# A change to a kernel

A Trainium2 kernel in raw Bass for eight cores. Each change is traced through the code before it is run; then its result is given, and at the end why.

## The inputs

The reference program's inputs, by name, type and shape, before any split over the cores:

~~~text
x: float32 [2, 128, 256]
ctx_1024: float32 [2, 2048, 128]
L0_xattn_Wq: float32 [256, 2048]
L0_xattn_Wk: float32 [128, 2048]
L0_xattn_Wv: float32 [128, 2048]
L0_xattn_Wo: float32 [2048, 256]
L0_xattn_gq: float32 [128]
L0_xattn_gk: float32 [128]
L0_attn_w_in: float32 [256, 768]
L0_attn_b_in: float32 [768]
L0_attn_w_out: float32 [256, 256]
L0_attn_b_out: float32 [256]
L0_ffn_w1: float32 [1024, 256]
L0_ffn_b1: float32 [1024]
L0_ffn_ln_g: float32 [1024]
L0_ffn_ln_b: float32 [1024]
L0_ffn_w2: float32 [256, 1024]
L0_ffn_b2: float32 [256]
L1_xattn_Wq: float32 [256, 256]
L1_xattn_bq: float32 [256]
L1_xattn_Wk: float32 [128, 256]
L1_xattn_bk: float32 [256]
L1_xattn_Wv: float32 [128, 256]
L1_xattn_bv: float32 [256]
L1_xattn_Wkv_dca: float32 [128, 512]
L1_xattn_bkv_dca: float32 [512]
L1_xattn_qn_w: float32 [16]
L1_xattn_qn_b: float32 [16]
L1_xattn_kn_w: float32 [16]
L1_xattn_kn_b: float32 [16]
L1_xattn_kn_dca_w: float32 [16]
L1_xattn_kn_dca_b: float32 [16]
L1_xattn_Wo: float32 [256, 256]
L1_xattn_bo: float32 [256]
L1_attn_qkv: float32 [256, 768]
L1_attn_o_proj: float32 [256, 256]
L1_attn_gamma: float32 [256]
L1_attn_beta: float32 [256]
L1_ffn_router_w: float32 [16, 256]
L1_ffn_expert_bias: float32 [16]
L1_ffn_gate_proj: float32 [16, 256, 224]
L1_ffn_up_proj: float32 [16, 256, 224]
L1_ffn_down_proj: float32 [16, 224, 256]
~~~

## The kernel

This version passes the check below. Parts that the changes do not touch are left out, as marked.

~~~python
from contextlib import ExitStack
import numpy as np
import concourse.bass as bass
from concourse import mybir
F32 = mybir.dt.float32
F32R = mybir.dt.float32r
BF16 = mybir.dt.bfloat16
ALU = mybir.AluOpType
ACT = mybir.ActivationFunctionType
AX = mybir.AxisListType
P = 128
EPS = 1e-5
def build(nc, a, out):
    B, S, D = a["x"].shape
    KV = a["ctx_1024"].shape[1]
    C = a["ctx_1024"].shape[2]
    H = 16
    HD0 = a["L0_xattn_gq"].shape[0]
    NC = KV // P
    KC = D // P
    G = 4
    NG = H // G
    R = out.shape[0]
    assert S == P and C == P and HD0 == P
    ctx = ExitStack()
    with ctx:
# ... lines 27 to 30 left out
        ps = ctx.enter_context(nc.psum_tensor("ps", [P, 8, 512], F32))
        ident = sb("ident", [P, P])
# ... lines 33 to 42 left out
        KB = 1024
# ... lines 44 to 47 left out
        def at(name, offset, shape, dt=F32):
            size = int(np.prod(shape[1:])) * mybir.dt.size(dt)
            assert offset + size <= ARENA
            return nc.alloc_sbuf_tensor_at(name, shape, dt, offset=base + int(offset))
# ... lines 52 to 68 left out
        gains = sb("gains", [P, 2])
# ... lines 70 to 89 left out
        HD = D // H
        QUAD_ROWS = 32
# ... lines 92 to 106 left out
        SA_VW = HD + 2
# ... lines 108 to 142 left out
        ff_stats = sb("ff_stats", [P, B, 2, 6])
        ff_mv = sb("ff_mv", [P, B, 2])
# ... lines 145 to 153 stand in the diff
        UNITS = H // QUAD * NC
        TILE = P // HD
        KBLOCKS = H // TILE * NC // 4
        TBLOCKS = NC // 4
# ... lines 158 to 161 left out
        VW = HD + 1
# ... lines 163 to 170 left out
        xb_rk = at("xb_rk", 104 * KB, [P, TBLOCKS, P])
        xb_rk_hi = at("xb_rk_hi", 100 * KB, [P, TBLOCKS, P], F32R)
        xb_rk_lo = at("xb_rk_lo", 102 * KB, [P, TBLOCKS, P], F32R)
        xb_sq = [at("xb_sq0", 96 * KB, [P, 4, 512]), at("xb_sq1", 88 * KB, [P, 4, 512])]
# ... lines 175 to 181 stand in the diff
        xb_vec = sb("xb_vec", [P, 6, HD])
        xb_gain = sb("xb_gain", [P, 2, HD])
# ... lines 184 to 186 left out
        xb_bd = at("xb_bd", 14 * KB, [P, 2 * D])
        xb_wo = at("xb_wo", 8 * KB, [P, KC, D])
# ... lines 189 to 198 stand in the diff
        xb_o = at("xb_o", 107 * KB, [P, D])
        xb_pdT = at("xb_pdT", 108 * KB, [P, KC, S])
        xb_qfT = at("xb_qfT", 109 * KB, [P, KC, S])
        xb_oh = at("xb_oh", 110 * KB, [P, H // QUAD * S])
        xb_kd = at("xb_kd", 100 * KB, [P, 2 * D])
        xb_kdm = at("xb_kdm", 62 * KB, [P, 2 * D])
        xb_kdT = at("xb_kdT", 40 * KB, [P, KC, P])
        xb_pd = at("xb_pd", 41 * KB, [P, D])
        xb_bkv = at("xb_bkv", 42 * KB, [P, 2 * D])
# ... lines 208 to 213 left out
        def quarter(ap, r):
            return ap.rearrange("p (g r n) -> p g r n", r=4, n=P)[:, :, r, :]
        def v_heads(c):
            return xb_v[:, c:c + 2, HD - 1:HD - 1 + H * VW].rearrange("p c (h d) -> p c h d", d=VW)[:, :, :, 0:HD]
        def heads(ap):
# ... lines 219 to 225 stand in the diff
        sb_g = at("sb_g", 10 * KB, [P, 2, D])
        sb_h = at("sb_h", 64 * KB, [P, D])
        sb_hT = at("sb_hT", 65 * KB, [P, KC, S])
        sb_wT = [at("sb_wqT", 106 * KB, [P, KC, D]), at("sb_wkT", 108 * KB, [P, KC, D]), at("sb_wvT", 62 * KB, [P, KC, D])]
        SB_BANKS = (3, 2, 3, 7, 3)
        sb_qk = at("sb_qk", 188 * KB, [P, KC, D])
        sb_vo = at("sb_vo", 190 * KB, [P, KC, D])
# ... lines 233 to 238 left out
        E = a["L1_ffn_router_w"].shape[0]
        TOP = 4
        EI = a["L1_ffn_gate_proj"].shape[2]
        IC = 2
# ... lines 243 to 252 stand in the diff
        mo_s = at("mo_s", 74 * KB, [R, E])
        mo_gt = at("mo_gt", 75 * KB, [R, E, E])
        mo_eq = at("mo_eq", 76 * KB, [R, E, E])
# ... lines 256 to 267 stand in the diff
            "ctx_rest_loaded": "DMA: its other chunks",
            "wk_loaded": "DMA: Wk of the first quarter of the heads",
            "wk2_loaded": "DMA: Wk of the second quarter",
            "wq_loaded": "DMA: Wq of the first half of the heads",
# ... lines 272 to 345 left out
            "ff_silu": "ACT: their silu",
            "ff_gelu": "ACT: their gelu",
            "ff_lnvar": "DVE: mean and variance of the inner layernorm",
            "ff_lnrstd": "Pool: its 1/deviation",
# ... lines 350 to 357 stand in the diff
            "xb_bk_done": "ACT: it in SBUF, the bank is read",
            "xb_k_psum": "TensorE: a block of centred k, transposed",
            "xb_k_sq": "ACT: its squares",
            "xb_k_kept": "ACT: the block with its bias in SBUF, its bank is read",
# ... lines 362 to 369 left out
            "xb_v_done": "ACT: them in SBUF, the bank is read",
            "xb_const": "Pool: the constants around v, then the order of the experts",
            "xb_q_psum": "TensorE: q, centred",
            "xb_q_sq": "ACT: its squares",
# ... lines 374 to 388 stand in the diff
            "xb_oT_psum": "TensorE: half of the heads transposed",
            "xb_oT_done": "DVE: them in SBUF",
            "xb_last_psum": "TensorE: the next step for the last rows, in the bank that holds no sums",
            "xb_last_copied": "DVE: that result (k and q one after the other) in SBUF",
# ... lines 393 to 396 left out
            "xb_pd_exp": "ACT: the exponentials of those",
            "xb_pd_done": "DVE: their probabilities",
            "xb_od_done": "DVE: their part of the heads with v's bias, bank 1 is read",
# ... lines 400 to 405 stand in the diff
            "sb_dve": "DVE: its next result",
            "mo_w_loaded": "DMA: the experts' gates and ups, five of the eight long ahead",
            "mo_down_loaded": "DMA: the experts' downs",
# ... lines 409 to 422 left out
        M = {name: sem(name) for name in semaphores}
        block = ctx.enter_context(nc.Block())
        @block.sync
        def _(sp):
            def load_context(first, last, loaded):
                sp.dma_start(ctx_nat[:, first:last, 0:C],
                             a["ctx_1024"][0].rearrange("(p c) d -> p c d", c=NC)[:, first:last, :]).then_inc(M[loaded], 16)
            half = H * HD0 // 2
            w_q = a["L0_xattn_Wq"].rearrange("(k p) n -> p k n", p=P)
            load_context(0, 4, "ctx_loaded")
            sp.dma_start(wk[:, 0:half // 2], a["L0_xattn_Wk"][:, 0:half // 2]).then_inc(M["wk_loaded"], 16)
            sp.dma_start(wk[:, half // 2:half], a["L0_xattn_Wk"][:, half // 2:half]).then_inc(M["wk2_loaded"], 16)
            sp.dma_start(x_sb[:, :, :], a["x"].rearrange("b s d -> s b d")).then_inc(M["x_loaded"], 16)
            sp.dma_start(wk[:, half:], a["L0_xattn_Wk"][:, half:]).then_inc(M["sa_w_loaded"], 16)
            load_context(4, NC, "ctx_rest_loaded")
            sp.dma_start(wq[:, :, 0:half], w_q[:, :, 0:half]).then_inc(M["wq_loaded"], 16)
            sp.dma_start(wq[:, :, half:], w_q[:, :, half:]).then_inc(M["wq2_loaded"], 16)
            sp.dma_start(causal[:, :], a["causal"]).then_inc(M["small_loaded"], 16)
            sp.dma_start(gains[:, 0:1], a["L0_xattn_gq"].rearrange("(p o) -> p o", o=1)).then_inc(M["small_loaded"], 16)
            sp.dma_start(gains[:, 1:2], a["L0_xattn_gk"].rearrange("(p o) -> p o", o=1)).then_inc(M["small_loaded"], 16)
# ... lines 443 to 447 left out
            def expert_weights(t, name, k):
                sp.dma_start(t[k][:, :, :, :].rearrange("p e k i -> p e (k i)"),
                             a[name][k * QUADS:(k + 1) * QUADS].rearrange("e (p k) i -> p e (k i)", k=KC)).then_inc(M["mo_w_loaded"], 16)
# ... lines 451 to 457 left out
            for j, name in enumerate(("qn_w", "qn_b", "kn_w", "kn_b", "kn_dca_w", "kn_dca_b")):
                sp.dma_start(xb_vec[:, j, :], a["L1_xattn_" + name].rearrange("(o n) -> o n", o=1).to_broadcast([P, HD])).then_inc(M["xb_wkv_loaded"], 16)
            sp.dma_start(xb_bq[:, :], a["L1_xattn_bq"].rearrange("(o n) -> o n", o=1).to_broadcast([P, D])).then_inc(M["xb_wkv_loaded"], 16)
            sp.dma_start(w_in[:, :, :], a["L0_attn_w_in"].rearrange("(k p) n -> p k n", p=P)).then_inc(M["sa_w_loaded"], 16)
            for j in range(KC):
                for q in range(P // QUAD_ROWS):
                    first = q % 2 * 2 * QUAD_ROWS + j * QUAD_ROWS
                    sp.dma_start(w_out[first:first + QUAD_ROWS, q // 2, :],
                                 a["L0_attn_w_out"][j * P + q * QUAD_ROWS:j * P + (q + 1) * QUAD_ROWS, :]).then_inc(M["sa_w_loaded"], 16)
# ... lines 467 to 477 left out
            for t, name in ((b1_all, "L0_ffn_b1"), (lng_all, "L0_ffn_ln_g"), (lnb_all, "L0_ffn_ln_b"), (b2_all, "L0_ffn_b2")):
                sp.dma_start(t[:, :], a[name].rearrange("(o n) -> o n", o=1).to_broadcast([P, a[name].shape[0]])).then_inc(M["ffb_loaded"], 16)
# ... lines 480 to 482 left out
            sp.dma_start_transpose(w2qT[:, :, :, :].rearrange("p o k n -> p (o k) n"), w2q[:, :, :].rearrange("p o i -> p (o i)")).then_inc(M["wqT_loaded"], 16)
# ... lines 484 to 506 stand in the diff
            sp.dma_start(xb_bd[:, :], a["L1_xattn_bkv_dca"].rearrange("(o n) -> o n", o=1).to_broadcast([P, 2 * D])).then_inc(last, 16)
            sp.dma_start(xb_wo[:, :, :], a["L1_xattn_Wo"].rearrange("(k p) n -> p k n", p=P)).then_inc(last, 16)
            sp.wait_ge(M["x_updated"], 3)
            sp.dma_start(xb_yd[:, :], a["ctx_1024"][0, KV - DCA:KV, :]).then_inc(last, 16)
            sp.dma_start(xb_wo_row[:, :], a["L1_xattn_bo"].rearrange("(o n) -> o n", o=1)).then_inc(last, 16)
            sp.dma_start(mo_bias[:, :], a["L1_ffn_expert_bias"].rearrange("(o n) -> o n", o=1).to_broadcast([P, E])).then_inc(M["mo_r_loaded"], 16)
# ... lines 513 to 531 stand in the diff
        @block.gpsimd
        def _(pool):
            links = [0]
            def chained(ins):
                links[0] += 1
                ins.then_inc(M["pool_chain"], 1)
                pool.wait_ge(M["pool_chain"], links[0])
# ... lines 539 to 547 left out
            for q in range(P // R):
                pool.tensor_copy(mo_sum[q * R:(q + 1) * R, :], ident[q * R:(q + 1) * R, q * R:(q + 1) * R]).then_inc(M["const_made"], 1)
# ... lines 550 to 578 left out
            for g in range(TBLOCKS):
                rows = head_rows[g * QUAD_ROWS:(g + 1) * QUAD_ROWS, :]
# ... lines 581 to 600 left out
                pool.tensor_tensor(quarter(xb_klo[b // 4][:, :], r), quarter(xb_k[b // 4][:, :], r), quarter(xb_khi[b // 4][:, :], r).bitcast(F32), ALU.subtract).then_inc(M["xb_k_low"], 1)
# ... lines 602 to 629 left out
        def _(act):
# ... lines 631 to 782 left out
            for b in range(B):
                act.wait_ge(M["ff_normed"], b + 1)
# ... lines 785 to 790 left out
            for b in range(B):
                for g in range(2):
                    act.wait_ge(M["ff_qT_psum"], 2 + 2 * b + g)
                    act.activation(ff_qT2[:, 4 * g:4 * g + 4, b * S:(b + 1) * S], ps[:, 4 + 2 * b + g, :], ACT.Copy).then_inc(M["ff_qT_done"], 1)
# ... lines 795 to 802 left out
            act.activation(xb_s32[:, 2, 0:H], xb_s32[:, 1, 0:H], ACT.Sqrt, scale=1.0 / HD, bias=eps2[:, 0:1]).then_inc(M["xb_q_sqrt"], 1)
# ... lines 804 to 817 stand in the diff
                    act.wait_ge(M["xb_pv_done"], m // 2 - PBUFS + 1)
                bank = SCORE_BANKS[m // 2 % 3]
                act.activation(xb_p[m // 2 % PBUFS][:, :, :], ps[:, bank:bank + 2, :], ACT.Exp, bias=xb_shift[:, 0:1]).then_inc(M["xb_p_done"], 1)
                if m == LAST_EXP:
                    act.wait_ge(M["xb_sd_centred"], 1)
                    act.activation(xb_pd[:, :], xb_pd[:, :], ACT.Exp, scale=SC).then_inc(M["xb_pd_exp"], 1)
            act.wait_ge(M["mo_psum"], 1)
            act.activation(mo_rT[:, :, :], ps[:, 2, 0:KC * E].rearrange("p (k e) -> p k e", k=KC), ACT.Copy).then_inc(M["mo_act"], 1)
            act.wait_ge(M["sb_psum"], 1)
            act.activation(sb_hT[:, :, :], ps[:, 0, 0:KC * S].rearrange("p (k s) -> p k s", k=KC), ACT.Copy).then_inc(M["sb_act"], 1)
            act.wait_ge(M["sb_psum"], 2)
            act.activation(sb_gT[:, :], ps[:, 1, 0:KC * R], ACT.Copy).then_inc(M["sb_act"], 1)
            act.wait_ge(M["sb_dve"], 2)
            act.activation(sb_s[:, :], sb_s[:, :], ACT.Exp, scale=float(D) ** -0.5, bias=sb_m[:, 1:2], accum_out=sb_m[:, 2:3]).then_inc(M["sb_act"], 1)
            act.wait_ge(M["sb_psum"], 4)
            act.activation(sb_pT[:, :], ps[:, 5, 0:R], ACT.Copy).then_inc(M["sb_act"], 1)
            act.wait_ge(M["sb_psum"], 5)
            act.activation(sb_oT[:, :, :], ps[:, 6, 0:KC * R].rearrange("p (k r) -> p k r", k=KC), ACT.Copy).then_inc(M["sb_act"], 1)
            act.wait_ge(M["xT_psum"], 4)
            act.activation(mo_xnT[:, :, :], ps[:, 0, 0:KC * R].rearrange("p (k r) -> p k r", k=KC), ACT.Copy).then_inc(M["mo_act"], 1)
            act.wait_ge(M["mo_centred"], 1)
            act.activation(mo_s[:, :], mo_s[:, :], ACT.Exp, accum_out=mo_m[:, 1:2]).then_inc(M["mo_act"], 1)
            def silu(k):
                act.wait_ge(M["mo_gu_psum"], k + 1)
                act.activation(mo_sg[:, k, :], ps[:, 3 + k, 0:EI], ACT.Silu).then_inc(M["mo_silu"], 1)
            def product_copy(k):
# ... lines 844 to 846 left out
                act.activation(mo_aT[:, k % 2, :, :], ps[0:IP, 1 - k % 2, 0:IC * P].rearrange("p (i n) -> p i n", i=IC), ACT.Copy).then_inc(M["mo_aT_done"], 1)
# ... lines 848 to 854 left out
        def _(dve):
            links = [0]
            def chained(ins):
                links[0] += 1
                ins.then_inc(M["dve_chain"], 1)
                dve.wait_ge(M["dve_chain"], links[0])
# ... lines 861 to 1097 left out
            for b in range(B):
                dve.wait_ge(M["ff_h_psum"], b + 1)
# ... lines 1100 to 1104 left out
            for b in range(B):
# ... lines 1106 to 1112 left out
                dve.scalar_tensor_tensor(out=ff_h2[:, b, :], in0=ff_h2[:, b, :], scalar=ff_rstd[:, b:b + 1], in1=lnb_all[:, :], op0=ALU.mult, op1=ALU.add).then_inc(M["ff_normed"], 1)
            dve.wait_ge(M["ff_normed"], B)
# ... lines 1115 to 1123 left out
            vec = lambda t, j, n=H: t[:, j, :].unsqueeze(1).to_broadcast([P, n, HD])
            dve.wait_ge(M["xb_q_sq"], 1)
            dve.tensor_reduce(xb_s32[:, 1, 0:H], heads(xb_t[:, :]), AX.X, ALU.add).then_inc(M["xb_q_ss"], 1)
            dve.wait_ge(M["xb_q_sqrt"], 1)
# ... lines 1128 to 1148 stand in the diff
            def last_rows(stage):
                if stage == 0:
                    dve.wait_ge(M["xb_last_psum"], 1)
                    dve.tensor_copy(xb_ydT[:, :, :], ps[:, 1, 0:DCA].unsqueeze(1).to_broadcast([P, 8, DCA])).then_inc(M["xb_last_copied"], 1)
                elif stage == 1:
                    dve.wait_ge(M["xb_last_psum"], 2)
                    chained(dve.tensor_tensor(xb_kd[:, :], ps[:, 1, :], xb_bd[:, :], ALU.add))
                    k, k2 = xb_kd[:, 0:D], xb_qk[:, :]
                    head_means(xb_d32[:, 0, :], heads(k), H)
                    chained(dve.tensor_tensor(heads(k), heads(k), per_head(xb_d32[:, 0, :], H), ALU.subtract))
                    chained(dve.tensor_tensor(k2, k, k, ALU.mult))
                    dve.tensor_reduce(xb_d32[:, 1, :], heads(k2), AX.X, ALU.add).then_inc(M["xb_kd_ss"], 1)
                elif stage == 5:
                    dve.wait_ge(M["xb_kd_rstd"], 1)
                    k = heads(xb_kd[:, 0:D])
                    chained(dve.tensor_tensor(k, k, per_head(xb_d32[:, 3, :], H), ALU.mult))
                    chained(dve.tensor_tensor(k, k, vec(xb_vec, 4), ALU.mult))
                    chained(dve.tensor_tensor(k, k, vec(xb_vec, 5), ALU.add))
                    dve.tensor_tensor(xb_kdm[:, :].rearrange("p (v h d) -> p v h d", h=8, d=HD), xb_kd[:, :].rearrange("p (v h d) -> p v h d", h=8, d=HD),
# ... lines 1168 to 1178 stand in the diff
                    dve.wait_ge(M["xb_pd_exp"], 1)
                    chained(dve.tensor_reduce(xb_d32[:, 1, :], pd, AX.X, ALU.add))
                    chained(dve.reciprocal(xb_d32[:, 2, :], xb_d32[:, 1, :]))
# ... lines 1182 to 1199 stand in the diff
            def joined(kc):
                r = slice(kc * P, (kc + 1) * P)
                dve.wait_ge(M["xb_od_done"], 1)
# ... lines 1203 to 1225 stand in the diff
                dve.wait_ge(M["y_psum"], 3 * B + b + 1)
                dve.tensor_tensor(x_sb[:, b, :], x_sb[:, b, :], ps[:, 3 + b, 0:D], ALU.add).then_inc(M["x_updated"], 1)
# ... lines 1228 to 1246 left out
            dve.wait_ge(M["mo_r_loaded"], 32)
# ... lines 1248 to 1250 left out
            dve.tensor_scalar(mo_s[:, :], mo_s[:, :], mo_m[:, 0:1], None, ALU.subtract).then_inc(M["mo_centred"], 1)
# ... lines 1252 to 1255 left out
            other = mo_s[:, :].unsqueeze(1).to_broadcast([R, E, E])
# ... lines 1257 to 1277 left out
        def _(pe):
# ... lines 1279 to 1342 left out
            def warm_up(n, bank=7):
                for _ in range(n):
                    pe.matmul(ps[:, bank, :], warm[:, :], warm[:, :].unsqueeze(1).to_broadcast([P, 4, P]), start=True, stop=True)
            def scores(i):
# ... lines 1347 to 1356 left out
                for t in range(2):
                    c = b * NC + 2 * c2 + t
                    bank = score_bank(i) + t
# ... lines 1360 to 1396 left out
            def weighted_sums(i):
# ... lines 1398 to 1404 left out
                for t in range(2):
                    c = b * NC + 2 * c2 + t
                    for h in range(G):
                        at = ps[:, 4 + 2 * (j % 2) + h // 2, (h % 2) * (C + 2):(h % 2) * (C + 2) + C + 1]
                        first = c2 == 0 and t == 0
# ... lines 1410 to 1489 left out
            def v_block(u):
# ... lines 1491 to 1494 left out
                for c in (2 * u, 2 * u + 1):
                    dst = ps[:, u % 2, c % 2 * D:(c % 2 + 1) * D]
# ... lines 1497 to 1515 left out
            for j in range(KC):
                pe.wait_ge(M["sa_qkT"], j + 1)
                pe.wait_ge(M["sa_km_done"], j + 1)
                for q in range(4):
                    rows = slice(q * QUAD_ROWS, (q + 1) * QUAD_ROWS)
# ... lines 1521 to 1535 left out
            for g in range(4):
                pe.wait_ge(M["sa_pT_done"], g + 1)
                for t in range(4):
                    first = (8 * (t // 2) + 2 * g + t % 2) * SA_VW
# ... lines 1540 to 1611 left out
            pe.wait_ge(M["sb_w_done"], 2)
# ... lines 1613 to 1617 left out
            pe.wait_ge(M["xb_k_norm"], KBLOCKS)
# ... lines 1619 to 1624 left out
            pe.wait_ge(M["sb_w_done"], 3)
# ... lines 1626 to 1629 left out
            last.then_inc(M["xb_q_psum"], 1)
# ... lines 1631 to 1686 stand in the diff
                    last = pe.matmul(ps[:, 1, :], xb_ydT[:, :, :].rearrange("p r k -> p (r k)"), xb_wd[:, :], start=True, stop=True)
# ... lines 1688 to 1739 stand in the diff
            output_part(1).then_inc(M["y_psum"], 1)
            pe.wait_ge(M["mo_r_loaded"], 32)
# ... lines 1742 to 1762 left out
            pe.transpose(ps[:, 5, 0:R], sb_s[:, :], ident[0:R, 0:R]).then_inc(M["sb_psum"], 1)
# ... lines 1764 to 1821 left out
def kernel(**inputs):
# ... lines 1823 to 1826 left out
    B, S, D = x.shape
    share = CORES // B
    rows = S // share
    nc = bacc.Bacc("TRN2", target_bir_lowering=False, num_devices=CORES)
    in_maps = []
    for core in range(CORES):
        b, first = core // share, core % share * rows
# ... lines 1834 to 1844 left out
~~~

## The check

Each version is built for the chip and then run in the instruction-level simulator with its race detector on. The run must end, and the outputs must be finite and agree with the reference within bounds. A version can fail by a data race, a semaphore race, a deadlock, NaN or inf, wrong values, a read of memory that it has not written, or a refusal by the build. The simulator fills memory that was never written with NaN and refuses most reads of bytes that still belong to an earlier tile.

## Change 1, to the kernel above

~~~diff
--- before.py
+++ after.py
@@ -145,9 +145,7 @@
         ff_rstd = sb("ff_rstd", [P, B])
         DCA = 16
         assert DCA == NC and B == 1
-        PAIRS = H // 2
         W = 3 * HD
-        PW = 2 * W
         EPS2 = 1e-6
         SC = float(HD) ** -0.5
         QUAD = 4
@@ -175,7 +173,6 @@
         xb_khi = [at("xb_khi0", 64 * KB, [P, NC * P], F32R), at("xb_khi1", 32 * KB, [P, NC * P], F32R)]
         xb_k = [at("xb_k0", 72 * KB, [P, NC * P]), at("xb_k1", 112 * KB, [P, NC * P])]
         xb_klo = [at("xb_klo0", 72 * KB, [P, NC * P], F32R), at("xb_klo1", 112 * KB, [P, NC * P], F32R)]
-        xb_kT = [at(f"xb_kT{n}", o * KB, [PW, NC * P], F32R) for n, o in enumerate((156, 164, 172, 180, 24, 64, 72, 88))]
         xb_v = at("xb_v", 44 * KB, [P, NC, HD + H * VW])
         xb_wq = at("xb_wq", 24 * KB, [P, KC, D])
         xb_bq = sb("xb_bq", [P, D])
@@ -189,10 +186,9 @@
         xb_wo_row = at("xb_wo_row", 103 * KB, [1, D])
         xb_p = [at(f"xb_p{i}", o * KB, [P, 2, QUAD * S]) for i, o in enumerate((0, 4, 96))]
         PBUFS = len(xb_p)
-        xb_qT2 = at("xb_qT2", 80 * KB, [PW, PAIRS, 2 * S], F32R)
+        xb_qhi = at("xb_qhi", 80 * KB, [P, 2, 2, S], F32R)
+        xb_qlo = at("xb_qlo", 82 * KB, [P, 2, 2, S], F32R)
         pair_mask = sb("pair_mask", [P, 2])
-        QT_BANKS = ((6, 0, 2), (7, 2, 4), (2, 4, 8))
-        xb_qn = at("xb_qn", 98 * KB, [P, PAIRS, 3, 2 * HD], F32R)
         xb_q = at("xb_q", 104 * KB, [P, D])
         xb_t = at("xb_t", 105 * KB, [P, D])
         xb_qk = at("xb_qk", 106 * KB, [P, D])
@@ -219,7 +215,8 @@
             return ap.rearrange("p (h d) -> p h d", d=HD)
         SCORE_BANKS = (4, 6, 2)
         BATCH = 4
-        LAST_BATCHES = {8: 0, 12: 1, 28: 6, 32: 8, 40: 11, 44: 12}
+        LAST_BATCHES = {8: 0, 12: 1, 24: 6, 28: 8, 44: 11, 48: 12}
+        HALF_UNITS = UNITS // 2
         LAST_EXP = 36
         sb_w = at("sb_w", 16 * KB, [P, KC, 3 * D])
         sb_wo = at("sb_wo", 22 * KB, [P, KC, D])
@@ -243,10 +240,10 @@
         IP = EI // IC
         QUADS = P // R
         GROUPS = E // QUADS
-        mo_gate = [at(f"mo_gate{k}", o * KB, [P, QUADS, KC, EI]) for k, o in enumerate((120, 134, 148, 33))]
-        mo_up = [at(f"mo_up{k}", o * KB, [P, QUADS, KC, EI]) for k, o in enumerate((127, 141, 112, 16))]
+        mo_gate = [at(f"mo_gate{k}", o * KB, [P, QUADS, KC, EI]) for k, o in enumerate((120, 134, 148, 88))]
+        mo_up = [at(f"mo_up{k}", o * KB, [P, QUADS, KC, EI]) for k, o in enumerate((127, 141, 24, 16))]
         mo_down = at("mo_down", 156 * KB, [IP, E, IC, D])
-        mo_r = at("mo_r", 119 * KB, [E, D])
+        mo_r = at("mo_r", 31 * KB, [E, D])
         mo_bias = at("mo_bias", 102.75 * KB, [P, E])
         mo_first = at("mo_first", 155 * KB, [P, E, E])
         mo_rT = at("mo_rT", 72 * KB, [P, KC, E])
@@ -256,12 +253,12 @@
         mo_rank = at("mo_rank", 77 * KB, [R, E])
         mo_sg = at("mo_sg", 78 * KB, [P, GROUPS, EI])
         mo_a = at("mo_a", 82 * KB, [P, GROUPS, EI])
-        mo_aT = at("mo_aT", 24 * KB, [IP, 2, IC, P])
-        mo_y = at("mo_y", 26 * KB, [P, D])
+        mo_aT = at("mo_aT", 67 * KB, [IP, 2, IC, P])
+        mo_y = at("mo_y", 70.5 * KB, [P, D])
         mo_m = sb("mo_m", [R, 3])
         mo_w = sb("mo_w", [P, GROUPS])
         mo_sum = sb("mo_sum", [P, R])
-        mo_xnT = at("mo_xnT", 27 * KB, [P, KC, R])
+        mo_xnT = at("mo_xnT", 71.5 * KB, [P, KC, R])
         semaphores = {
             "x_loaded": "DMA: x",
             "ctx_loaded": "DMA: the context's first four chunks",
@@ -350,8 +347,6 @@
             "ff_normed": "DVE: a sequence through the inner layernorm",
             "xb_wkv_loaded": "DMA: the second cross attention's weights of k and v, its gains and q's bias, then its weights of q",
             "xb_d_loaded": "DMA: the last rows, their weights, the output's and the biases of k and v everywhere",
-            "xb_kT0_loaded": "DMA: the first eight heads' k in stacked rows",
-            "xb_kT1_loaded": "DMA: the other heads' k in stacked rows",
             "xb_w_split": "DVE: the weights of k (centred) and v in high and low parts, then k's bias centred",
             "xb_q_ready": "DVE: q's gains times k's and the shift of the scores, then Wq and bq centred",
             "xb_bk_psum": "TensorE: k's bias in a column",
@@ -374,15 +369,13 @@
             "xb_q_ss": "DVE: their sums",
             "xb_q_sqrt": "ACT: the deviations",
             "xb_q_done": "DVE: q with its gains, for the last rows",
-            "xb_qk_high": "DVE: high part of q times k's gains",
-            "xb_qk_high2": "ACT: that part once more",
-            "xb_qk_low": "DVE: its low part",
-            "xb_qT_psum": "TensorE: pairs of heads of the stacked q transposed, in banks 6, 7 and 2",
-            "xb_qT_upper": "ACT: the first heads of those pairs in SBUF, by bank 6, 7, 2",
-            "xb_qT_lower": "DVE: their second heads in SBUF, by bank 7, 6, 2",
-            "xb_s_psum": "TensorE: two units' scores",
+            "xb_qk_done": "DVE: q times k's gains",
+            "xb_qT_psum": "TensorE: it transposed, eight heads in a bank's quarter",
+            "xb_qT_high": "DVE: eight heads' high part, even and odd heads apart",
+            "xb_qT_low": "DVE: their low part",
+            "xb_s_psum": "TensorE: four heads' scores with two chunks",
             "xb_p_done": "ACT: their exponentials, the banks are read",
-            "xb_pv_done": "TensorE: the units' sums, xb_p is read",
+            "xb_pv_done": "TensorE: their sums, xb_p is read",
             "xb_oh_done": "DVE: four heads' sums in SBUF, the bank is read",
             "xb_ohT_psum": "TensorE: them transposed",
             "xb_o_done": "DVE: four heads divided (their bank is read), or half of the heads added to the last rows' part",
@@ -400,6 +393,7 @@
             "sb_w_loaded": "DMA: the single-headed attention's weights",
             "sb_w_psum": "TensorE: Wq, Wk or Wv of it transposed, then Wq times Wk transposed, then Wv times Wo",
             "sb_w_done": "ACT, for the last one DVE: that in SBUF, its bank is read",
+            "sb_vo_done": "DVE: the single head\'s product of v and o in SBUF",
             "sb_rstd_done": "Pool: the factor of its two norms",
             "sb_psum": "TensorE: its next product",
             "sb_act": "ACT: its next result",
@@ -484,23 +478,17 @@
             sp.wait_ge(M["y_psum"], 2)
             sp.dma_start(sb_w[:, :, :], a["L1_attn_qkv"].rearrange("(k p) n -> p k n", p=P)).then_inc(M["sb_w_loaded"], 16)
             sp.dma_start(sb_wo[:, :, :], a["L1_attn_o_proj"].rearrange("(k p) n -> p k n", p=P)).then_inc(M["sb_w_loaded"], 16)
-            def stack_keys(t, loaded):
-                def quadrant(j, part, n):
-                    sp.dma_start(xb_kT[t * TILE // 2 + n][j * QUAD_ROWS:(j + 1) * QUAD_ROWS, :].bitcast(F32),
-                                 part[n * QUAD_ROWS:(n + 1) * QUAD_ROWS, :].bitcast(F32)).then_inc(loaded, 16)
-                sp.wait_ge(M["xb_k_high"], (t + 1) * TBLOCKS)
-                for j, n in ((0, 0), (2, 1), (0, 1), (2, 0), (0, 2), (2, 3), (0, 3), (2, 2)):
-                    if t == 0 and n == 2 and j == 0:
-                        sp.wait_ge(M["ff_normed"], B)
-                    quadrant(j, xb_khi[t], n)
-                sp.wait_ge(M["xb_k_low"], (t + 1) * TBLOCKS)
-                for n in (2, 0, 3, 1):
-                    quadrant(1, xb_klo[t], n)
             sp.wait_ge(M["ff_h_done"], 1)
             last = M["xb_d_loaded"]
             for j, name in enumerate(("L1_xattn_bk", "L1_xattn_bv")):
                 sp.dma_start(xb_bkv[:, j * D:(j + 1) * D], a[name].rearrange("(o n) -> o n", o=1).to_broadcast([P, D])).then_inc(last, 16)
-            stack_keys(0, M["xb_kT0_loaded"])
+            def down_weights(first, last):
+                for e in range(first, last, 4):
+                    sp.dma_start(mo_down[:, e:e + 4, :, :].rearrange("p e i n -> p e (i n)"),
+                                 a["L1_ffn_down_proj"][e:e + 4].rearrange("e (p i) n -> p e (i n)", i=IC)).then_inc(M["mo_down_loaded"], 16)
+            sp.wait_ge(M["ff_normed"], B)
+            sp.wait_ge(M["ff_h_psum"], 1)
+            down_weights(0, E // 2)
             sp.wait_ge(M["xb_v_psum"], VBLOCKS)
             sp.wait_ge(M["xb_k_psum"], KBLOCKS)
             sp.dma_start(xb_wd[:, :], a["L1_xattn_Wkv_dca"]).then_inc(last, 16)
@@ -513,19 +501,14 @@
             sp.wait_ge(M["sb_w_psum"], 1)
             for j, name in enumerate(("L1_attn_gamma", "L1_attn_beta")):
                 sp.dma_start(sb_g[:, j, :], a[name].rearrange("(o n) -> o n", o=1).to_broadcast([P, D])).then_inc(M["sb_w_loaded"], 16)
-            sp.wait_ge(M["xb_kT0_loaded"], 12 * 16)
             sp.wait_ge(M["xb_q_psum"], 1)
-            stack_keys(1, M["xb_kT1_loaded"])
             sp.wait_ge(M["sb_w_psum"], 5)
             expert_weights(mo_up, "L1_ffn_up_proj", 3)
-            sp.wait_ge(M["xb_kT1_loaded"], 12 * 16)
-            sp.dma_start(mo_r[:, :], a["L1_ffn_router_w"]).then_inc(M["mo_r_loaded"], 16)
             expert_weights(mo_up, "L1_ffn_up_proj", 2)
             expert_weights(mo_gate, "L1_ffn_gate_proj", 3)
-            sp.wait_ge(M["xb_s_psum"], UNITS // 4)
-            for e in range(0, E, 4):
-                sp.dma_start(mo_down[:, e:e + 4, :, :].rearrange("p e i n -> p e (i n)"),
-                             a["L1_ffn_down_proj"][e:e + 4].rearrange("e (p i) n -> p e (i n)", i=IC)).then_inc(M["mo_down_loaded"], 16)
+            sp.dma_start(mo_r[:, :], a["L1_ffn_router_w"]).then_inc(M["mo_r_loaded"], 16)
+            sp.wait_ge(M["xb_s_psum"], HALF_UNITS // 2)
+            down_weights(E // 2, E)
             sp.wait_ge(M["x_updated"], 6 * B)
             sp.dma_start(out, x_sb[0:R, 0, :]).then_inc(M["out_done"], 16)
             sp.wait_ge(M["out_done"], 16)
@@ -804,14 +787,6 @@
             act.activation(xb_den[:, 0:1], eps2[:, 0:1], ACT.Exp)
             single_head_copy(3)
             act.wait_ge(M["xb_q_ready"], 1)
-            act.wait_ge(M["xb_qk_high"], 1)
-            act.activation(xb_qn[:, :, 1, :], xb_qn[:, :, 0, :].bitcast(F32), ACT.Copy).then_inc(M["xb_qk_high2"], 1)
-            for g, (bank, first, last) in enumerate(QT_BANKS):
-                act.wait_ge(M["xb_qT_psum"], g + 1)
-                if g == 1:
-                    act.wait_ge(M["xb_qT_lower"], 1)
-                act.activation(xb_qT2[:, first:last, 0:S], ps[0:PW, bank, 0:(last - first) * S].rearrange("p (n s) -> p n s", s=S), ACT.Copy,
-                               scale=pair_mask[0:PW, 0:1]).then_inc(M["xb_qT_upper"], 1)
             for m in range(0, UNITS, 2):
                 act.wait_ge(M["xb_s_psum"], m // 2 + 1)
                 if m // 2 >= PBUFS:
@@ -1128,21 +1103,21 @@
             chained(dve.reciprocal(xb_s32[:, 3, 0:H], xb_s32[:, 2, 0:H]))
             chained(dve.tensor_tensor(heads(xb_q[:, :]), heads(ps[:, 1, 0:D]), per_head(xb_s32[:, 3, 0:H], H), ALU.mult))
             chained(dve.tensor_tensor(heads(xb_qk[:, :]), heads(xb_q[:, :]), vec(xb_gain, 0), ALU.mult))
-            chained(dve.tensor_tensor(heads(xb_qk[:, :]), heads(xb_qk[:, :]), vec(xb_gain, 1), ALU.add))
-            by_pair = xb_qk[:, :].rearrange("p (n i) -> p n i", i=2 * HD)
-            dve.tensor_copy(xb_qn[:, :, 0, :], by_pair).then_inc(M["xb_qk_high"], 1)
-            dve.wait_ge(M["xb_qk_high"], 1)
-            dve.tensor_tensor(xb_qn[:, :, 2, :], by_pair, xb_qn[:, :, 0, :].bitcast(F32), ALU.subtract).then_inc(M["xb_qk_low"], 1)
+            dve.tensor_tensor(heads(xb_qk[:, :]), heads(xb_qk[:, :]), vec(xb_gain, 1), ALU.add).then_inc(M["xb_qk_done"], 1)
+            def queries(t):
+                q = ps[:, 1, t * S:(t + 1) * S]
+                dve.tensor_tensor(xb_qhi[:, t, :, :], q.unsqueeze(1).to_broadcast([P, 2, S]), pair_mask[:, :].unsqueeze(2).to_broadcast([P, 2, S]),
+                                  ALU.mult).then_inc(M["xb_qT_high"], 1)
+                dve.wait_ge(M["xb_qT_high"], t + 1)
+                for i in range(2):
+                    last = dve.scalar_tensor_tensor(out=xb_qlo[:, t, i, :], in0=q, scalar=pair_mask[:, i:i + 1], in1=xb_qhi[:, t, i, :].bitcast(F32),
+                                                    op0=ALU.mult, op1=ALU.subtract)
+                last.then_inc(M["xb_qT_low"], 1)
+            dve.wait_ge(M["xb_qT_psum"], 1)
+            queries(0)
             dve.wait_ge(M["sb_w_psum"], 5)
-            dve.tensor_copy(sb_vo[:, :, :], ps[:, SB_BANKS[4], :].rearrange("p (k d) -> p k d", k=KC)).then_inc(M["sb_w_done"], 1)
-            for g in (1, 0, 2):
-                bank, first, last = QT_BANKS[g]
-                if g == 1:
-                    dve.wait_ge(M["xb_qT_psum"], 2)
-                else:
-                    dve.wait_ge(M["xb_qT_upper"], g + 1)
-                dve.tensor_scalar(xb_qT2[:, first:last, S:2 * S], ps[0:PW, bank, 0:(last - first) * S].rearrange("p (n s) -> p n s", s=S),
-                                  pair_mask[0:PW, 1:2], None, ALU.mult).then_inc(M["xb_qT_lower"], 1)
+            dve.tensor_copy(sb_vo[:, :, :], ps[:, SB_BANKS[4], :].rearrange("p (k d) -> p k d", k=KC)).then_inc(M["sb_vo_done"], 1)
+            queries(1)
             chained(dve.tensor_tensor(heads(xb_q[:, :]), heads(xb_q[:, :]), vec(xb_vec, 0), ALU.mult))
             dve.tensor_tensor(heads(xb_q[:, :]), heads(xb_q[:, :]), vec(xb_vec, 1), ALU.add).then_inc(M["xb_q_done"], 1)
             pd = heads(xb_pd[:, :])
@@ -1168,11 +1143,11 @@
                                       head_mask[:, :].unsqueeze(1).unsqueeze(3).to_broadcast([P, 4, 8, HD]), ALU.mult).then_inc(M["xb_kdm_done"], 1)
                 elif stage == 6:
                     dve.wait_ge(M["xb_last_psum"], 3)
-                    for dst, half in ((xb_kdT, ps[:, 0, 0:D]), (xb_qfT, ps[:, 0, D:2 * D])):
+                    for dst, half in ((xb_kdT, ps[:, 1, 0:D]), (xb_qfT, ps[:, 1, D:2 * D])):
                         dve.tensor_copy(dst[:, :, :], half.rearrange("p (k s) -> p k s", k=KC)).then_inc(M["xb_last_copied"], 1)
                 elif stage == 8:
                     dve.wait_ge(M["xb_last_psum"], 4)
-                    sd = ps[:, 0, 0:D].rearrange("p (h k) -> p h k", k=DCA)
+                    sd = ps[:, 1, 0:D].rearrange("p (h k) -> p h k", k=DCA)
                     chained(dve.tensor_reduce(xb_d32[:, 0, :], sd, AX.X, ALU.max))
                     dve.tensor_tensor(pd, sd, per_head(xb_d32[:, 0, :], H), ALU.subtract).then_inc(M["xb_sd_centred"], 1)
                 elif stage == 10:
@@ -1182,18 +1157,18 @@
                     dve.tensor_tensor(pd, pd, per_head(xb_d32[:, 2, :], H), ALU.mult).then_inc(M["xb_pd_done"], 1)
                 elif stage == 11:
                     dve.wait_ge(M["xb_last_psum"], 5)
-                    dve.tensor_copy(xb_pdT[:, :, :], ps[:, 1, 0:D].rearrange("p (k s) -> p k s", k=KC)).then_inc(M["xb_last_copied"], 1)
+                    dve.tensor_copy(xb_pdT[:, :, :], ps[:, 0, 0:D].rearrange("p (k s) -> p k s", k=KC)).then_inc(M["xb_last_copied"], 1)
                 elif stage == 12:
                     dve.wait_ge(M["xb_last_psum"], 6)
                     dve.wait_ge(M["xb_d_loaded"], 7 * 16)
-                    dve.tensor_tensor(heads(xb_o[:, :]), heads(ps[:, 1, 0:D]), xb_bkv[:, :].rearrange("p (h v d) -> p h v d", v=2, d=HD)[:, :, 1, :],
+                    dve.tensor_tensor(heads(xb_o[:, :]), heads(ps[:, 0, 0:D]), xb_bkv[:, :].rearrange("p (h v d) -> p h v d", v=2, d=HD)[:, :, 1, :],
                                       ALU.add).then_inc(M["xb_od_done"], 1)
-            def sums_copy(n):
-                dve.wait_ge(M["xb_pv_done"], (n + 1) * NC // 2)
-                dve.tensor_copy(xb_oh[:, n * S:(n + 1) * S], ps[:, n % 2, n * S:(n + 1) * S]).then_inc(M["xb_oh_done"], 1)
+            def sums_copy(t):
+                dve.wait_ge(M["xb_pv_done"], (t + 1) * HALF_UNITS // 2)
+                dve.tensor_copy(xb_oh[:, t * 2 * S:(t + 1) * 2 * S], ps[:, t, 0:2 * S]).then_inc(M["xb_oh_done"], 1)
             def outputs(n):
-                dve.wait_ge(M["xb_ohT_psum"], n + 1)
-                o = ps[:, n % 2, n * S:(n + 1) * S].rearrange("p (h d) -> p h d", h=QUAD)
+                dve.wait_ge(M["xb_ohT_psum"], n // 2 + 1)
+                o = ps[:, n // 2, n % 2 * S:(n % 2 + 1) * S].rearrange("p (h d) -> p h d", h=QUAD)
                 chained(dve.reciprocal(xb_den[:, n * QUAD:(n + 1) * QUAD], o[:, :, 2 * HD - 1]))
                 dve.tensor_tensor(heads(xb_t[:, n * QUAD * HD:(n + 1) * QUAD * HD]), o[:, :, HD - 1:2 * HD - 1],
                                   per_head(xb_den[:, n * QUAD:(n + 1) * QUAD], QUAD), ALU.mult).then_inc(M["xb_o_done"], 1)
@@ -1203,23 +1178,17 @@
                 dve.wait_ge(M["xb_o_done"], (2, 5)[kc])
                 dve.tensor_tensor(xb_o[:, r], xb_o[:, r], xb_t[:, r], ALU.add).then_inc(M["xb_o_done"], 1)
                 dve.wait_ge(M["xb_oT_psum"], kc + 1)
-                dve.tensor_copy(xb_qfT[:, kc, :], ps[:, 1, kc * S:(kc + 1) * S]).then_inc(M["xb_oT_done"], 1)
-            last_rows(0)
-            last_rows(1)
+                dve.tensor_copy(xb_qfT[:, kc, :], ps[:, kc, kc * S:(kc + 1) * S]).then_inc(M["xb_oT_done"], 1)
+            for stage in (0, 1, 5, 6, 8):
+                last_rows(stage)
             sums_copy(0)
-            last_rows(5)
             outputs(0)
-            last_rows(6)
-            last_rows(8)
+            outputs(1)
+            for stage in (10, 11, 12):
+                last_rows(stage)
+            joined(0)
             sums_copy(1)
-            last_rows(10)
-            outputs(1)
-            last_rows(11)
-            last_rows(12)
-            joined(0)
-            sums_copy(2)
             outputs(2)
-            sums_copy(3)
             outputs(3)
             joined(1)
             for b in range(B):
@@ -1631,56 +1600,66 @@
             single_head_product(1)
             pe.wait_ge(M["x_updated"], 3)
             pe.wait_ge(M["xb_k_norm"], KBLOCKS)
-            warm_up(9, QT_BANKS[0][0])
-            pe.wait_ge(M["xb_qk_high2"], 1)
-            pe.wait_ge(M["xb_qk_low"], 1)
-            for bank, first, last in QT_BANKS:
-                for j in range(first, last):
-                    done = pe.transpose(ps[0:PW, bank, (j - first) * S:(j - first + 1) * S], xb_qn[:, j, :, :].bitcast(F32).rearrange("p b i -> p (b i)"), ident[:, :])
-                done.then_inc(M["xb_qT_psum"], 1)
-            def scores_t(m):
-                n, c = m // NC, m % NC
-                if m == 0:
-                    pe.wait_ge(M["xb_kT0_loaded"], 12 * 16)
+            warm_up(5, 6)
+            pe.wait_ge(M["xb_qk_done"], 1)
+            for t in range(2):
+                last = pe.transpose(ps[:, 1, t * S:(t + 1) * S], xb_qk[:, t * P:(t + 1) * P], ident[:, :])
+            last.then_inc(M["xb_qT_psum"], 1)
+            def scores_t(b):
+                t, first = b // (NC // 2), b % (NC // 2) * 2
+                if b == 0:
+                    pe.wait_ge(M["xb_k_high"], TBLOCKS)
+                    pe.wait_ge(M["xb_k_low"], TBLOCKS)
                     pe.wait_ge(M["sb_w_done"], 4)
-                    warm_up(3, 4)
-                if m == UNITS // 2:
-                    pe.wait_ge(M["xb_kT1_loaded"], 12 * 16)
-                if m == 0 or m == 2:
-                    pe.wait_ge(M["xb_qT_upper"], m // 2 + 1)
-                    pe.wait_ge(M["xb_qT_lower"], 2)
-                if m == 4:
-                    pe.wait_ge(M["xb_qT_upper"], 3)
-                    pe.wait_ge(M["xb_qT_lower"], 3)
-                    pe.wait_ge(M["sb_w_done"], 5)
-                if m >= 6 and m % 2 == 0:
-                    pe.wait_ge(M["xb_p_done"], m // 2 - 2)
-                for t in range(2):
-                    last = pe.matmul(ps[:, SCORE_BANKS[m // 2 % 3] + m % 2, t * 2 * S:(t + 1) * 2 * S], xb_kT[2 * n + t][:, c * P:(c + 1) * P], xb_qT2[:, 2 * n + t, :],
-                                     start=True, stop=True)
-                if m % 2 == 1:
-                    last.then_inc(M["xb_s_psum"], 1)
-            def head_sums(m):
-                n, c = m // NC, m % NC
-                if m == 0:
+                    warm_up(2, 4)
+                    pe.wait_ge(M["xb_qT_high"], 1)
+                if b == 1:
+                    pe.wait_ge(M["sb_vo_done"], 1)
+                if b == NC // 2:
+                    pe.wait_ge(M["xb_k_high"], KBLOCKS)
+                    pe.wait_ge(M["xb_k_low"], KBLOCKS)
+                    pe.wait_ge(M["xb_qT_low"], 2)
+                if b >= 1:
+                    pe.wait_ge(M["xb_p_done"], 2 * b - 1)
+                for c in (first, first + 1):
+                    for k, q in ((xb_khi, xb_qhi), (xb_klo, xb_qhi), (xb_khi, xb_qlo)):
+                        if b == 0 and c == 0 and q is xb_qlo:
+                            pe.wait_ge(M["xb_qT_low"], 1)
+                        for j in range(4):
+                            rows = slice(j * QUAD_ROWS, (j + 1) * QUAD_ROWS)
+                            bank = SCORE_BANKS[(2 * b + j // 2) % 3] + j % 2
+                            last = pe.matmul(ps[:, bank, c % 2 * 2 * S:(c % 2 + 1) * 2 * S], k[t][rows, c * P:(c + 1) * P], q[rows, t, :, :],
+                                             start=(k is xb_khi and q is xb_qhi), stop=(q is xb_qlo), skip_group_check=True)
+                            if c == first + 1 and q is xb_qlo and j % 2 == 1:
+                                last.then_inc(M["xb_s_psum"], 1)
+            def head_sums(b):
+                t, first = b // (NC // 2), b % (NC // 2) * 2
+                if b == 0:
                     pe.wait_ge(M["xb_const"], 2)
-                if m % 2 == 0:
-                    pe.wait_ge(M["xb_p_done"], m // 2 + 1)
-                if m == NC:
-                    pe.wait_ge(M["xb_kd_ss"], 1)
-                elif m == 2 * NC:
+                elif first == 0:
                     pe.wait_ge(M["xb_sd_centred"], 1)
-                elif m == 3 * NC:
-                    pe.wait_ge(M["xb_oT_done"], 1)
-                for q in range(QUAD):
-                    h = n * QUAD + q
-                    last = pe.matmul(ps[32 * q:32 * q + 32, n % 2, n * S:(n + 1) * S], xb_v[0:P - 1, c, h * VW:h * VW + 2 * HD],
-                                     xb_p[m // 2 % PBUFS][0:P - 1, m % 2, q * S:(q + 1) * S], start=(c == 0), stop=(c == NC - 1), skip_group_check=True)
-                if m % 2 == 1:
-                    last.then_inc(M["xb_pv_done"], 1)
+                def chunk(i, c):
+                    for q in range(QUAD):
+                        h = (2 * t + i) * QUAD + q
+                        last = pe.matmul(ps[32 * q:32 * q + 32, t, i * S:(i + 1) * S], xb_v[0:P - 1, c, h * VW:h * VW + 2 * HD],
+                                         xb_p[(2 * b + i) % PBUFS][0:P - 1, q // 2, (c % 2 * 2 + q % 2) * S:(c % 2 * 2 + q % 2 + 1) * S],
+                                         start=(c == 0 and i == 0), stop=(c == NC - 1), skip_group_check=True)
+                    if c == first + 1:
+                        last.then_inc(M["xb_pv_done"], 1)
+                if first == 0:
+                    pe.wait_ge(M["xb_p_done"], 2 * b + 2)
+                    for c in (0, 1):
+                        chunk(0, c)
+                        chunk(1, c)
+                else:
+                    for i in range(2):
+                        pe.wait_ge(M["xb_p_done"], 2 * b + 1 + i)
+                        chunk(i, first)
+                        chunk(i, first + 1)
             def last_rows(stage):
                 if stage == 0:
                     pe.wait_ge(M["xb_d_loaded"], 7 * 16)
+                    pe.wait_ge(M["xb_qT_low"], 2)
                     last = pe.transpose(ps[:, 1, 0:DCA], xb_yd[:, :], ident[0:DCA, 0:DCA])
                 elif stage == 1:
                     pe.wait_ge(M["xb_last_copied"], 1)
@@ -1688,52 +1667,51 @@
                 elif stage == 6:
                     pe.wait_ge(M["xb_kdm_done"], 1)
                     pe.wait_ge(M["xb_q_done"], 1)
-                    pe.wait_ge(M["xb_o_done"], 1)
                     for kc in range(KC):
-                        pe.transpose(ps[:, 0, kc * P:(kc + 1) * P], xb_kdm[:, kc * P:(kc + 1) * P], ident[:, :])
+                        pe.transpose(ps[:, 1, kc * P:(kc + 1) * P], xb_kdm[:, kc * P:(kc + 1) * P], ident[:, :])
                     for kc in range(KC):
-                        last = pe.transpose(ps[:, 0, D + kc * S:D + (kc + 1) * S], xb_q[:, kc * P:(kc + 1) * P], ident[:, :])
+                        last = pe.transpose(ps[:, 1, D + kc * S:D + (kc + 1) * S], xb_q[:, kc * P:(kc + 1) * P], ident[:, :])
                 elif stage == 8:
                     pe.wait_ge(M["xb_last_copied"], 3)
                     for kc in range(KC):
-                        last = pe.matmul(ps[:, 0, kc * P:(kc + 1) * P], xb_qfT[:, kc, :], xb_kdT[:, kc, :], start=True, stop=True)
+                        last = pe.matmul(ps[:, 1, kc * P:(kc + 1) * P], xb_qfT[:, kc, :], xb_kdT[:, kc, :], start=True, stop=True)
                 elif stage == 11:
                     pe.wait_ge(M["xb_pd_done"], 1)
                     pe.wait_ge(M["xb_o_done"], 2)
                     for kc in range(KC):
-                        last = pe.transpose(ps[:, 1, kc * S:(kc + 1) * S], xb_pd[:, kc * P:(kc + 1) * P], ident[:, :])
+                        last = pe.transpose(ps[:, 0, kc * S:(kc + 1) * S], xb_pd[:, kc * P:(kc + 1) * P], ident[:, :])
                 elif stage == 12:
                     pe.wait_ge(M["xb_last_copied"], 4)
                     for kc in range(KC):
-                        last = pe.matmul(ps[:, 1, kc * P:(kc + 1) * P], xb_pdT[:, kc, :], xb_kdm[:, D + kc * P:D + (kc + 1) * P], start=True, stop=True)
+                        last = pe.matmul(ps[:, 0, kc * P:(kc + 1) * P], xb_pdT[:, kc, :], xb_kdm[:, D + kc * P:D + (kc + 1) * P], start=True, stop=True)
                 else:
                     return
                 last.then_inc(M["xb_last_psum"], 1)
-            def sums_transpose(n):
-                pe.wait_ge(M["xb_oh_done"], n + 1)
-                pe.transpose(ps[:, n % 2, n * S:(n + 1) * S], xb_oh[:, n * S:(n + 1) * S], ident[:, :]).then_inc(M["xb_ohT_psum"], 1)
+            def sums_transpose(t):
+                pe.wait_ge(M["xb_oh_done"], t + 1)
+                for n in (2 * t, 2 * t + 1):
+                    last = pe.transpose(ps[:, t, n % 2 * S:(n % 2 + 1) * S], xb_oh[:, n * S:(n + 1) * S], ident[:, :])
+                last.then_inc(M["xb_ohT_psum"], 1)
             def output_transpose(kc):
                 pe.wait_ge(M["xb_o_done"], (3, 6)[kc])
-                pe.transpose(ps[:, 1, kc * S:(kc + 1) * S], xb_o[:, kc * P:(kc + 1) * P], ident[:, :]).then_inc(M["xb_oT_psum"], 1)
+                pe.transpose(ps[:, kc, kc * S:(kc + 1) * S], xb_o[:, kc * P:(kc + 1) * P], ident[:, :]).then_inc(M["xb_oT_psum"], 1)
             def output_part(kc):
                 pe.wait_ge(M["xb_oT_done"], kc + 1)
                 return pe.matmul(ps[:, 3, 0:D], xb_qfT[:, kc, :], xb_wo[:, kc, :], start=False, stop=(kc == KC - 1))
             for first in range(0, UNITS, BATCH):
-                for m in range(first, first + BATCH):
-                    scores_t(m)
+                scores_t(first // BATCH)
                 if first in LAST_BATCHES:
                     last_rows(LAST_BATCHES[first])
-                elif first > NC and first % NC == BATCH:
-                    sums_transpose(first // NC - 1)
-                elif first == 3 * NC:
+                elif first == HALF_UNITS + 2 * BATCH:
+                    sums_transpose(0)
+                elif first == UNITS - 2 * BATCH:
                     output_transpose(0)
-                for m in range(max(first - BATCH, 0), first):
-                    head_sums(m)
+                if first > 0:
+                    head_sums(first // BATCH - 1)
             pe.matmul(ps[:, 3, 0:D], ones[0:1, :], xb_wo_row[:, :], start=True, stop=False)
             output_part(0)
-            for m in range(UNITS - BATCH, UNITS):
-                head_sums(m)
-            sums_transpose(3)
+            head_sums(UNITS // BATCH - 1)
+            sums_transpose(1)
             hold_clock(5, 3)
             output_transpose(1)
             hold_clock(5, 2)
~~~

### Trace

1. Hunks in order.
 - PAIRS and PW go; W stays.
 - The stacked xb_kT goes. xb_qhi (80 KB) and xb_qlo (82 KB), [P,2,2,S] F32R, replace xb_qT2 and xb_qn.
 - LAST_BATCHES changes; HALF_UNITS = 32.
 - mo_gate[3] moves to 88 KB, mo_up[2] to 24, mo_r to 31, mo_aT to 67, mo_y to 70.5, mo_xnT to 71.5.
 - Semaphores: the kT, qk_high/high2/low and qT_upper/lower ones go; xb_qk_done, xb_qT_high, xb_qT_low and sb_vo_done come.
 - SP: no stacking; mo_down is loaded in two halves.
 - ACT: the q copies go.
 - DVE: queries(t); the last rows swap banks 1 and 0; sums are copied per half.
 - PE: scores from 32-row tiles, sums per half, new schedule.

2. Sizes: HD = 16, NC = 16, UNITS = 64, so 16 batches b and 32 pairs. TBLOCKS = 4, KBLOCKS = 8. khi and klo take 8 KB each: khi0 64–72, klo0 72–80, khi1 32–40, klo1 112–120. xb_qhi is 80–82 and xb_qlo 82–84. xb_p[2] is 96–100. None of these overlap.

3. Do the moved weights strike a live buffer? Spacings of 7 KB give mo_up[2] 24–31, mo_r 31–32, mo_gate[3] 88–95. xb_wq (24–26) is released by `sp.wait_ge(M["xb_q_psum"], 1)`. xb_sq1 (88–96) holds squares of k. The DMA follows sb_w_psum >= 5, and PE had passed its earlier `pe.wait_ge(M["xb_k_norm"], KBLOCKS)` before `single_head_product(1)`. khi1 and klo1, now live to the end, are no longer overlaid by mo_gate[3], mo_up[2] or mo_r. mo_aT, mo_y and mo_xnT lie in khi0, whose last read is in b = 7. The hidden sb_ buffers cannot be placed.

4. mo_down's first half fills 156–172 KB after ff_normed and ff_h_psum. Before, xb_kT0 and xb_kT1 went there after ff_h_done and xb_k_high >= 4. The former occupants are in hidden lines. The second half follows xb_s_psum >= 16. There are still four DMAs on mo_down_loaded; mo_r_loaded still reaches 32.

5. Queries. PE transposes both halves of xb_qk into bank 1 after xb_qk_done, which follows DVE's last read of q there. One increment of xb_qT_psum follows the second transpose. queries(0) reads `ps[:, 1, 0:S]` and pair_mask: one PSUM tensor input, legal for VectorE. The low part takes PSUM in0, SBUF in1 and a pointer scalar. `dve.wait_ge(M["xb_qT_high"], t + 1)` covers the same-engine read of xb_qhi. The outputs are F32R, as the matmuls want.

6. In the printed lines pair_mask was read only in rows 0:96; now all 128 are read. Are rows 96–127 written? It is declared [P, 2], but its writer is among the left-out lines. PW is gone, so that writer cannot use that name. This stays a residual risk.

7. Do the numbers agree? Tile t holds 8 heads; quadrant j holds heads 8t+2j and 8t+2j+1. Masked q gives even and odd columns. Score columns are c%2·256 + parity·128 in bank j%2 of pair 2b+j//2. head_sums reads h = (2t+i)·4+q from `[q // 2, (c%2*2 + q%2)*S]`, with q = 2(j%2)+parity: the same head. The products khi·qhi, klo·qhi and khi·qlo are what the stacked rows summed.

8. Do row tiles collide in PSUM? The Trainium skill's PSUM page says two TensorE row tiles may not write one bank at once. For b = 0, j = 0..3 use banks 4, 5, 6, 7; for b = 1, banks 2, 3, 4, 5. The four are always distinct, and each accumulates its three products within one row tile. The second c's start clears bits only after the first c's group has ended.

9. Bank reuse: pair 2b+1 takes the bank pair of 2b−2, needing p_done >= 2b−1, the exact wait. At b = 1 bank 3 needs the vo copy: `pe.wait_ge(M["sb_vo_done"], 1)`. b = 0 needs bank 7, held by sb_w_done >= 4. sb_w_done now gets only ACT's increments, so DVE cannot fill that count. No printed wait asks for 5; a hidden one would hang.

10. xb_s_psum rises twice per batch, at j = 1 and j = 3, 32 in all, as ACT's loop wants. The skill's TensorE page has matmuls complete in program order, so j = 1 covers j = 0. xb_pv_done also rises in pair order. ACT's pair p waits pv_done >= p−2, freeing buffer p%3. Circularity? scores_t(b+1) needs pair 2b's exponentials, which need pv_done 2b−2; head_sums(b−1), issued earlier, gives 2b. No cycle.

11. Sums: start only at c = 0, i = 0. In each quadrant that clears the whole bank's bits, so i = 1 at c = 0 overwrites its own columns; the `first == 0` branch issues chunk(0, 0) before chunk(1, 0). This is the skill's first-matmul idiom on disjoint columns. The `start` expression closes it.

12. Last rows: stage 0 at first = 8 waits xb_qT_low 2, so DVE is done with bank 1. Stages 1, 6, 8 run at 12, 24, 28 in bank 1, each behind the previous DVE read (kdm_done, last_copied 3). head_sums(8), the first writer of sums in bank 1, waits xb_sd_centred. On DVE, sums_copy(0) wants pv_done 16, reached at first = 32. sums_transpose(0) at 40 waits oh_done 1.

13. Stage 11 at 44 waits pd_done and xb_o_done 2, so both outputs have read bank 0. pd_exp comes after ACT's pair 18, whose scores belong to b = 9. Stage 12 at 48 waits last_copied 4 (1 + 2 + 1). output_transpose(0) at 56 needs xb_o_done 3, from joined(0). xb_o_done then runs 4, 5, 6, matching `(3, 6)[kc]`. DVE blocks in sums_copy(1) only after oT_done 1, which output_part(0) awaits before head_sums(15). No cycle.

14. Bank 3 for the output: pair 29 was its last score user. head_sums(14) waits p_done 30 before the `ones` matmul. The read is finished.

15. SP order: ff_normed was awaited there before as well; xb_q_psum and sb_w_psum 5 precede the scores and need no later DMA. `xb_d_loaded` still counts seven.

16. Weighing: no printed line gives a certain fault. The riskiest new accesses are the row-tiled scores, closed by `bank = SCORE_BANKS[(2 * b + j // 2) % 3] + j % 2` with the p_done wait. What remains is pair_mask's last quadrant, a possible hidden wait on sb_w_done 5, and the occupants of 156–172 KB. The forecast is a pass.

Verdict before the run: it passes the check (chance of passing: 77 in 100).

### Result

The version passed the check.

## Why change 1 passed

A near version failed with a semaphore race:

~~~text
SemaphoreRace: DVE (I-1685) increments semaphore 232:sb_w_done from 4 to 5 and is not ordered after PE (I-3215)'s wait for it >= 4, which can be met by Activation (I-1002) (incremented it to 4) and also by this update: on hardware the wait may pass after either.
~~~

From that version to this one:

~~~diff
--- before.py
+++ after.py
@@ -394,4 +394,5 @@
             "sb_w_psum": "TensorE: Wq, Wk or Wv of it transposed, then Wq times Wk transposed, then Wv times Wo",
             "sb_w_done": "ACT, for the last one DVE: that in SBUF, its bank is read",
+            "sb_vo_done": "DVE: the single head\'s product of v and o in SBUF",
             "sb_rstd_done": "Pool: the factor of its two norms",
             "sb_psum": "TensorE: its next product",
@@ -1116,5 +1117,5 @@
             queries(0)
             dve.wait_ge(M["sb_w_psum"], 5)
-            dve.tensor_copy(sb_vo[:, :, :], ps[:, SB_BANKS[4], :].rearrange("p (k d) -> p k d", k=KC)).then_inc(M["sb_w_done"], 1)
+            dve.tensor_copy(sb_vo[:, :, :], ps[:, SB_BANKS[4], :].rearrange("p (k d) -> p k d", k=KC)).then_inc(M["sb_vo_done"], 1)
             queries(1)
             chained(dve.tensor_tensor(heads(xb_q[:, :]), heads(xb_q[:, :]), vec(xb_vec, 0), ALU.mult))
@@ -1614,5 +1615,5 @@
                     pe.wait_ge(M["xb_qT_high"], 1)
                 if b == 1:
-                    pe.wait_ge(M["sb_w_done"], 5)
+                    pe.wait_ge(M["sb_vo_done"], 1)
                 if b == NC // 2:
                     pe.wait_ge(M["xb_k_high"], KBLOCKS)
~~~

The weakest place is PE's `pe.wait_ge(M["sb_w_done"], 4)` before its first scores, which write banks 4 to 7. `SB_BANKS[3]` is bank 7, and ACT's copy out of it should be the fourth increment; the body of `single_head_copy` is left out.

The near version let DVE's copy to `sb_vo` add the fifth increment to the same semaphore. That copy waits for `sb_w_psum` 5, and no printed line makes it wait for PE's wait or for ACT's fourth increment. The message says so: the wait for 4 "can be met by Activation (I-1002)" and also by DVE (I-1685). A count of three from ACT and one from DVE would look the same. The rule is the checker's: an increment that a `>=` wait did not count is safe when it is ordered after that wait or after the increments that the wait counted, and it can race only when it is ordered after neither.

With `.then_inc(M["sb_vo_done"], 1)` and `pe.wait_ge(M["sb_vo_done"], 1)`, DVE no longer touches that count.

The old kernel had both the DVE increment and the wait for 4. There PE first waited `pe.wait_ge(M["xb_qk_high2"], 1)`, raised by ACT after `single_head_copy(3)`, so the count of 4 already stood. Change 1 removes that edge.

On a chip, an early pass could let PE write bank 7 while ACT reads it (not run).

The trace in hindsight. The forecast was right, and step 9 decided it: "sb_w_done now gets only ACT's increments, so DVE cannot fill that count". It did not record that the removed `xb_qk_high2` wait had ordered this before.

The recounts agree: 16 batches, 32 pairs, `xb_s_psum` reaching 32, `xb_last_copied` 1 + 2 + 1, `xb_o_done` 3 and 6, seven loads on `xb_d_loaded`.

Steps 3, 4 and 6 rested partly on left-out lines, as did step 9 for ACT's increments. The pass settles for the simulator that no hidden wait for `sb_w_done` 5 hangs, that `pair_mask` rows 96 to 127 raise no fault, and that the loads into 156 to 172 KB raise none.

To carry over. When a change removes an engine's step and the wait on it, check each counting semaphore that two engines increment: a wait for a lower count may have been safe only because that removed wait already proved the count reached.
